# A change to a kernel

A Trainium2 kernel in raw Bass. Each change is traced through the code before it is run; then its result is given, and at the end why.

## The inputs

From the reference program:

~~~python
kernel_name = 'mk_adj_resnorm_d4_adj_128_6c685b'
~~~

The reference program's inputs, by name, type and shape:

~~~text
x: float32 [16, 1024, 128]
adj: float32 [16, 1024, 1024]
nodemask: int32 [16, 1024]
L0_gnn_U: float32 [128, 128]
L1_gnn_Wv: float32 [128, 128]
L1_gnn_bv: float32 [128]
L1_gnn_Wk: float32 [128, 128]
L1_gnn_bk: float32 [128]
L1_gnn_Wq: float32 [128, 128]
L1_gnn_bq: float32 [128]
L2_gnn_W: float32 [128, 128]
L2_gnn_a: float32 [4, 64]
L3_gnn_Wr1: float32 [128, 128]
L3_gnn_Wx1: float32 [128, 128]
L3_gnn_b1: float32 [128]
L3_gnn_g1: float32 [128]
L3_gnn_be1: float32 [128]
L3_gnn_Wr2: float32 [128, 128]
L3_gnn_Wx2: float32 [128, 128]
L3_gnn_b2: float32 [128]
L3_gnn_g2: float32 [128]
L3_gnn_be2: float32 [128]
L3_gnn_Wr3: float32 [128, 128]
L3_gnn_Wx3: float32 [128, 128]
L3_gnn_b3: float32 [128]
L3_gnn_g3: float32 [128]
L3_gnn_be3: float32 [128]
L3_gnn_Wl: float32 [384, 128]
L3_gnn_bl: float32 [128]
~~~

## The kernel

This version passes the check below. Parts that the changes do not touch are left out, as marked.

~~~python
from contextlib import ExitStack
import concourse.bass as bass
from concourse import mybir
G, N, D = 16, 1024, 128
P = 128
T = N // P
HALF = N // 2
HEADS = 4
DH = D // HEADS
EPS = 1e-5
BIG = 9.0e15
CLAMP = 9.0e13
SLOPE = 0.2
W32 = 32
CH = N // W32
QB = 2
GROUP = 4 * QB
MAGIC = 8388608.0
USES_START = ["xt", "y", "agg", "agg"]
def uses_of(first=False, last=False):
    u = ["x1t", "q", "k", "v", "s", "s"] + ([] if first else ["x3t"])
    for i in range(T):
        u += ["t"] + (["s"] if i + 2 < T else []) + ["o"]
    u += ([] if last else ["xt", "y"]) + ["x2t", "wh", "wh", "sj"] + ([] if last else ["agg", "agg"])
    return u + ["qa", "sj", "qa", "sj", "qa", "sj", "qa"]
USES = uses_of()
RING = 3
HEAD_SLOT = 3
PLAN = (2, 1, 1, 1, 1, 1, 1, 2, 1, 1, 0, 2, 2, 2, 2)
PLAN_LATE = (0, 0, 0, 0, 0, 0, 0, 0, 0, 2, 2, 4, 4, 4, 4)
# ... lines 31 to 45 stand in the diff
    f32, bf16, f16 = mybir.dt.float32, mybir.dt.bfloat16, mybir.dt.float16
    u8, i32 = mybir.dt.uint8, mybir.dt.int32
    ALU, ACT, AX = mybir.AluOpType, mybir.ActivationFunctionType, mybir.AxisListType
    V, A, PE, GP = nc.vector, nc.scalar, nc.tensor, nc.gpsimd
    x, adj, mask_rows, U0, Wv, bv, Wk, bk, Wq, bq, W2, a2 = S.inputs_0_to_2
    dilated, x3_dram, h_dram = S.dilated, S.x3_dram, S.h_dram
    ident, ident16, row0, eps_t = S.ident, S.ident16, S.row0, S.eps_t
    ctx = ExitStack()
    with ctx:
        def sb(name, shape, dt):
            return ctx.enter_context(nc.sbuf_tensor(name, shape, dt))
        def sem(name):
            return ctx.enter_context(nc.semaphore(name))
        bigI = sb("bigI", [P, P], bf16)
        ones0 = sb("ones0", [P, P], bf16)
        negbig = sb("negbig", [P, HALF], bf16)
# ... lines 62 to 68 left out
        adjb = [sb(f"adj{i}", [P, T, N], bf16) for i in range(2)]
        xns = [sb(f"xn{i}", [P, T, D], f32) for i in range(2)]
        xTs = [sb(f"xT{i}", [P, N], f32) for i in range(2)]
        pN = sb("pN", [P, 2, N], f32)
        wload = pN[:, 0, 0:4 * D].rearrange("p (i d) -> p i d", i=4)
        pT_qa = sb("pT_qa", [P, HEADS * T * 66], f32)
        pT = pT_qa[:, 0:2 * N].rearrange("p (i j c) -> p i j c", i=2, j=T)
        qa = pT_qa[:, :].rearrange("p (h t c) -> p h t c", h=HEADS, t=T)
        qT = sb("qT", [P, N], f32)
        kT = sb("kT", [P, N], f32)
        y3 = pN[:, :, :].rearrange("p i c -> p (i c)").bitcast(bf16)[:, 0:3 * T * (D + 1)]\
            .rearrange("p (s t c) -> p s t c", s=3, t=T)
        y_rest = kT[:, :].rearrange("p (t c) -> p t c", t=T)
        agg = qT[:, :].rearrange("p (t c) -> p t c", t=T)
# ... lines 83 to 87 left out
        rden = sb("rden", [P, T], f32)
# ... lines 89 to 91 left out
        mv = sb("mv", [P, T, 2], f32)
        std = sb("std", [P, T], f32)
        shift = sb("shift", [P, T], f32)
# ... lines 95 to 103 left out
        bias = sb("bias", [P, QB, CH], f32)
# ... lines 105 to 116 left out
        num, even_up, big, first, last, after = (small[:, i, :] for i in range(6))
# ... lines 118 to 129 left out
        ps = ctx.enter_context(nc.psum_tensor("ps", [P, SLOTS, N], f32))
# ... lines 131 to 137 left out
        full = {k: sem(f"{k}_in_psum") for k in counts(USES)}
        read = {k: sem(f"{k}_read") for k in counts(USES)}
        s_adj = [sem(f"adj{i}_loaded") for i in range(2)]
        s_x = [sem(f"x{i}_loaded") for i in range(2)]
        s_parts = sem("y_parts_ready")
# ... lines 143 to 145 left out
        s_shift = sem("shift_ready")
# ... lines 147 to 166 left out
        cn = counts(USES)
        def done(b, kind, i=0):
# ... lines 169 to 173 left out
        def nth(b, kind_count, i=0):
            return b * kind_count + (i + 1)
        block = ctx.enter_context(nc.Block())
        @block.sync
        def _(sp):
# ... lines 179 to 191 left out
            def graph(b, par, last=False, more=True):
                sp.wait_ge(s_xn, norm(b, 2, last))
                sp.dma_start(x3_dram[b].rearrange("(t p) d -> p t d", p=P), xns[par][:, :, :]).then_inc(s_xnst, 16)
                sp.wait_ge(read["x3t"], nth(b, 1))
                sp.dma_start(h_dram[0, b], xTs[par][:, :]).then_inc(s_hT, 16)
                if more:
                    sp.wait_ge(s_xnst, nth(b, 16, 15))
                    load(b + 2, par)
            def store_dilation(half):
                sp.wait_ge(s_dil, half + 1)
# ... lines 202 to 224 left out
        def _(gp):
# ... lines 226 to 234 left out
            gp.drain()
# ... lines 236 to 240 left out
            gp.drain()
            for q in range(4):
# ... lines 243 to 245 left out
                gp.drain()
# ... lines 247 to 249 left out
                gp.drain()
            GP.tensor_copy(ident16[:, :], ident[:, :])
            GP.tensor_scalar(bigI[:, :], ident[:, :], BIG, None, ALU.mult)
            gp.drain().then_inc(s_const, 1)
            def wait(semaphore, value):
                gp.wait_ge(semaphore, value)
                gp.sem_inc(s_turn, 1)
            def load_adj(b, par, first_one=False):
                if not first_one:
                    gp.wait_ge(s_used, (b - 1) * TILES2)
                gp.dma_start(adjb[par][:, :, :], adj[b].rearrange("(t p) c -> p t c", p=P)).then_inc(s_adj[par], 16)
            def load_dilation(half):
                for q in range(4):
                    for g in range(QB):
# ... lines 264 to 266 left out
                        gp.dma_start(mrow_i[32 * q:32 * q + 32, g, :], mask_rows[b]).then_inc(s_M, 16)
            def graph(b, par, more=True, second_half=False):
                for i in range(T):
                    wait(read["s"], done(b, "s", i))
                    GP.tensor_scalar(pN[:, i % 2, :], pN[:, i % 2, :], 1.0, None, ALU.min)
                    gp.drain().then_inc(s_clamped, 1)
                if second_half:
                    wait(s_Mst, 16 * GROUP)
                    load_dilation(1)
                wait(s_smax, nth(b, 1))
                GP.partition_all_reduce(gmax[:, :], smax[:, :], P, bass.bass_isa.ReduceOp.max).then_inc(s_gmax, 1)
                for h in range(HEADS):
                    for i in range(TP):
                        wait(s_sgn, nth(b, TILES2, T * h + i))
                        GP.tensor_tensor(sgn[:, i, :], sgn[:, i, :], adjb[par][:, i, :], ALU.mult)
                        gp.drain().then_inc(s_ind, 1)
                if more:
                    load_adj(b + 2, par)
# ... lines 285 to 298 left out
        def _(pe):
# ... lines 300 to 305 left out
            PE.matmul(ps[:, 1, 0:2 * HEADS], wt[:, 3, :], ablk[:, :], start=True, stop=True).then_inc(s_wa, 1)
            pe.wait_ge(s_wac, 1)
            def ring(b, uses, before):
                at = [0]
                def slot():
                    n = at[0]
                    at[0] += 1
                    if n >= RING:
                        pe.wait_ge(read[uses[n - RING]], done(b, uses[n - RING], number(uses, n - RING)))
                    elif before == USES_START:
                        pe.wait_ge(read["agg"], 2)
                    elif before:
                        m = max(m for m in range(len(before)) if m % RING == n)
                        pe.wait_ge(read[before[m]], done(b - 1, before[m], number(before, m)))
                    return ps[:, n % RING, :]
                return slot
            def transposes(slot, kind, src):
                o = slot()
                for t in range(T):
                    ins = PE.transpose(o[:, P * t:P * t + P], src[:, t, :], ident[:, :])
                ins.then_inc(full[kind], 1)
            def x_times_u(b, par, slot):
# ... lines 328 to 331 left out
                for t in range(T):
                    ins = PE.matmul(o[:, P * t:P * t + P], xTs[par][:, P * t:P * t + P], u0[:, :], start=True, stop=True)
                ins.then_inc(full["y"], 1)
            def aggregate(b, par, slot):
                pe.wait_ge(s_adj[par], half_of(b, par))
                pe.wait_ge(s_parts, nth(b, 1))
                for i in range(T):
                    if i % 4 == 0:
                        o = slot()
                    r = 256 * (i % 4)
                    for j in range(T):
                        w = adjb[par][:, j, P * i:P * i + P]
                        PE.matmul(o[:, r:r + 129], w, y3[:, 0, j, :], start=(j == 0), stop=False)
                        PE.matmul(o[:, r:r + 128], w, y3[:, 1, j, 0:D], start=False, stop=False)
                        ins = PE.matmul(o[:, r:r + 128], w, y3[:, 2, j, 0:D], start=False, stop=(j == T - 1))
                    if i % 4 == 3:
                        ins.then_inc(full["agg"], 1)
            def graph(b, par, before=USES, last=False):
                first = before == USES_START
                uses = uses_of(first, last)
# ... lines 352 to 355 left out
                for kind, w in (("q", 2), ("k", 1)):
                    o = slot()
                    pe.wait_ge(read["x1t"], nth(b, 1))
                    for c in range(2):
                        ins = PE.matmul(o[:, HALF * c:HALF * c + HALF], wt[:, w, :], xT[:, HALF * c:HALF * c + HALF],
# ... lines 361 to 363 left out
                for t in range(T):
                    PE.matmul(o[:, P * t:P * t + P], xT[:, P * t:P * t + P], wt[:, 0, :], start=True, stop=False)
                    ins = PE.matmul(o[:, P * t:P * t + P], row0[:, :], bvrow[:, :], start=False, stop=True)
# ... lines 367 to 477 left out
                def slot(kind):
                    n = uses.index(kind, at[0])
                    at[0] = n + 1
                    act.wait_ge(full[kind], done(b, kind, number(uses, n)))
                    return ps[:, n % RING, :]
# ... lines 483 to 591 left out
        def _(v):
# ... lines 593 to 712 left out
            def ring(b, uses):
                at = [0]
                def slot(kind):
                    n = uses.index(kind, at[0])
                    at[0] = n + 1
                    v.wait_ge(full[kind], done(b, kind, number(uses, n)))
                    return ps[:, n % RING, :]
# ... lines 720 to 728 left out
            def scale_and_shift(count):
                v.wait_ge(s_std, count)
# ... lines 731 to 733 left out
                v.drain().then_inc(s_shift, 1)
            def y_parts(slot):
# ... lines 736 to 739 left out
                V.tensor_tensor(y_rest, y, y3[:, 0, :, 0:D], ALU.subtract).then_inc(read["y"], 1)
# ... lines 741 to 745 left out
                V.tensor_copy(y3[:, 2, :, 0:D], y_rest).then_inc(s_parts, 1)
            def degrees(slot, c):
                a = slot("agg").rearrange("p (t d) -> p t d", t=4)
                V.reciprocal(odn[:, 4 * c:4 * c + 4], a[:, :, D]).then_inc(s_aggd, 1)
            def add_aggregate(b, xn):
                v.wait_ge(read["agg"], nth(b, 2, 1))
                V.tensor_tensor(xn[:, :, :], xn[:, :, :], agg, ALU.add)
            def graph(b, par, t0, plan=PLAN, first=False, last=False):
                pieces = [p for s in range(4) for p in dilation_pieces(t0 + s)]
                uses = uses_of(first, last)
# ... lines 756 to 768 left out
                def row_max(i):
                    V.reduce_max(mx[:, 0, i:i + 1], slot("s"), AX.X)
                    v.drain()
                    V.tensor_scalar(mx[:, 1, i:i + 1], mx[:, 0, i:i + 1], CLAMP, -1.0, ALU.min, ALU.mult).then_inc(s_nmx, 1)
                uses_of_o = [n for n, kind in enumerate(uses) if kind == "o"]
                def add_attended(i):
                    v.wait_ge(full["o"], done(b, "o", i))
# ... lines 776 to 794 left out
                v.wait_ge(read["wh"], nth(b, cn["wh"], 1))
# ... lines 796 to 818 left out
                def mask(h):
                    for i in range(TP, T):
                        v.wait_ge(s_sgn, nth(b, TILES2, T * h + i))
                        V.tensor_tensor(sgn[:, i, :], sgn[:, i, :], adjb[par][:, i, :], ALU.mult).then_inc(s_indv, 1)
                def combine(h):
                    v.wait_ge(s_used, nth(b, TILES2, T * h + T - 1))
                    o = ps[:, HEAD_SLOT, :].rearrange("p (t d) -> p t d", t=T)
                    v.wait_ge(read["qa"], done(b, "qa", h))
# ... lines 827 to 856 left out
            def start_half(half):
                v.wait_ge(s_M, 32 * GROUP * (half + 1))
# ... lines 859 to 873 left out
            with v.Fori(1, G // 4) as pair:
                for par in range(2):
                    graph(pair * 2 + par, par, pair * 8 + 4 * par)
# ... lines 877 to 879 left out
            with v.Fori(1, G // 4 - 1) as pair:
                for par in range(2):
                    graph(pair * 2 + (GROUP + par), par, pair * 8 + 4 * par)
            graph(G - 2, 0, CH - 8)
            graph(G - 1, 1, CH - 4, plan=PLAN_LAST, last=True)
            scale_and_shift(norm(G - 1, 2, True))
            v.drain().then_inc(s_dil, 1)
def layer_3(nc, S):
    f32, bf16, u8, i32 = mybir.dt.float32, mybir.dt.bfloat16, mybir.dt.uint8, mybir.dt.int32
    ALU, ACT, AX = mybir.AluOpType, mybir.ActivationFunctionType, mybir.AxisListType
    V, A, PE, GP = nc.vector, nc.scalar, nc.tensor, nc.gpsimd
    mask_tiles, blocks, Wl, bl = S.inputs_3
    ident, ident16, row0, eps_t = S.ident, S.ident16, S.row0, S.eps_t
    L = len(blocks)
    ctx = ExitStack()
    with ctx:
        def sb(name, shape, dt):
            return ctx.enter_context(nc.sbuf_tensor(name, shape, dt))
        def sem(name):
            return ctx.enter_context(nc.semaphore(name))
        wrx = sb("wrx", [P, L, 2 * D], f32)
        wrx_s = sb("wrx_s", [P, 2 * D], f32)
        wl = sb("wl", [P, L, D], f32)
        wl_s = sb("wl_s", [P, L, D], f32)
        brow = sb("brow", [P, L + 1, 2 * D], f32)
        gb = sb("gb", [P, L, 2], f32)
        crow = sb("crow", [P, 2 * D], f32)
        blrow = sb("blrow", [P, D], f32)
        mask_i = sb("mask_i", [P, G, T], i32)
        mf = sb("mf", [P, G, T], f32)
        ad = [sb(f"ad{i}", [P, T, N], bf16) for i in range(2)]
        adt = [sb(f"adt{i}", [P, T, N], bf16) for i in range(2)]
# ... lines 912 to 925 stand in the diff
        xo = [sb(f"xo{i}", [P, T, D], f32) for i in range(2)]
# ... lines 927 to 944 stand in the diff
        s_bns = sem("bn_std_ready")
        s_beta = sem("beta_ready")
        s_crow = sem("crow_in_psum")
        s_crowc = sem("crow_copied")
        s_pin = [sem(f"final{i}_loaded") for i in range(2)]
        s_pp = sem("projection_in_psum")
# ... lines 951 to 956 stand in the diff
            return g * count + (i + 1)
        def even(g, par):
            return g * 8 + (16 - 8 * par)
        def each_graph(eng, body):
            body(0, 0, True)
            body(1, 1, True)
# ... lines 963 to 968 stand in the diff
            sp.dma_start(mask_i[:, :, :], mask_tiles).then_inc(s_w, 16)
            for l, (Wr, Wx, b, g, be) in enumerate(blocks):
                sp.dma_start(wrx[:, l, 0:D], Wr).then_inc(s_w, 16)
                sp.dma_start(wrx[:, l, D:2 * D], Wx).then_inc(s_w, 16)
                sp.dma_start(wl[:, l, :], Wl[D * l:D * l + D, :]).then_inc(s_w, 16)
                sp.dma_start(gb[:, l, 0:1], g.rearrange("(d o) -> d o", o=1)).then_inc(s_w, 16)
                sp.dma_start(gb[:, l, 1:2], be.rearrange("(d o) -> d o", o=1)).then_inc(s_w, 16)
            sp.wait_ge(S.zeroed, 1)
            for l, (Wr, Wx, b, g, be) in enumerate(blocks):
                sp.dma_start(brow[0:1, l, D:2 * D], b.rearrange("(o d) -> o d", o=1)).then_inc(s_w, 16)
            sp.dma_start(brow[0:1, L, 0:D], bl.rearrange("(o d) -> o d", o=1)).then_inc(s_w, 16)
            for l in range(L):
# ... lines 981 to 1011 stand in the diff
                if not peeled:
                    final_store(b - 2, par)
            def final_store(b, par):
                sp.wait_ge(s_out, nth(b, 1))
                sp.dma_start(S.out[b].rearrange("(t p) d -> p t d", p=P), xo[par][:, :, :]).then_inc(s_st[par], 16)
            each_graph(sp, final)
            for par in range(2):
                final_store(G - 2 + par, par)
            for par in range(2):
                sp.wait_ge(s_st[par], 8 * G)
# ... lines 1022 to 1183 stand in the diff
                    V.reciprocal(nrm[:, :], nrm[:, :])
                    v.drain()
# ... lines 1186 to 1198 stand in the diff
                v.drain()
                V.tensor_tensor(bn[:, 4:5], bn[:, 0:1], bn[:, 0:1], ALU.mult)
                v.drain()
                V.tensor_tensor(bn[:, 2:3], bn[:, 1:2], bn[:, 4:5], ALU.subtract)
                v.drain().then_inc(s_bnv, 1)
                v.wait_ge(s_bns, l + 1)
                V.reciprocal(bn[:, 5:6], bn[:, 3:4])
                v.drain()
                V.tensor_tensor(bn[:, 5:6], bn[:, 5:6], gb[:, l, 0:1], ALU.mult)
                v.drain()
                V.tensor_tensor(bn[:, 6:7], bn[:, 0:1], bn[:, 5:6], ALU.mult)
                v.drain()
                V.tensor_tensor(bn[:, 6:7], gb[:, l, 1:2], bn[:, 6:7], ALU.subtract)
                v.drain()
                V.tensor_copy(betas[:, l, :], bn[:, 6:7].broadcast_to([P, P]))
                V.tensor_scalar(wl_s[:, l, :], wl[:, l, :], bn[:, 5:6], None, ALU.mult)
# ... lines 1215 to 1243 stand in the diff
                for t in range(T):
# ... lines 1245 to 1255 stand in the diff
    S.dilated = nc.dram_tensor("dilated", [G, N, N], u8, kind="Internal").ap()
    S.adt_dram = nc.dram_tensor("adt_dram", [G, P, T, N], bf16, kind="Internal").ap()
    S.x3_dram = nc.dram_tensor("x3_dram", [G, N, D], f32, kind="Internal").ap()
    S.h_dram = nc.dram_tensor("h_dram", [4, G, D, N], f32, kind="Internal").ap()
    with ExitStack() as ctx:
        S.ident = ctx.enter_context(nc.sbuf_tensor("ident", [P, P], f32))
        S.ident16 = ctx.enter_context(nc.sbuf_tensor("ident16", [P, P], bf16))
        S.row0 = ctx.enter_context(nc.sbuf_tensor("row0", [P, P], f32))
        S.eps_t = ctx.enter_context(nc.sbuf_tensor("eps_t", [P, 1], f32))
        S.zeroed = ctx.enter_context(nc.semaphore("bias_rows_zeroed"))
        layers_0_to_2(nc, S)
        layer_3(nc, S)
# ... lines 1268 to 1271 left out
def kernel(**inputs):
# ... lines 1273 to 1278 left out
    def give(name, a):
        arrays[name] = a
        ap[name] = nc.dram_tensor(name, a.shape, mybir.dt.from_np(a.dtype), kind="ExternalInput").ap()
# ... lines 1282 to 1288 left out
    out = nc.dram_tensor("out", (G, N, D), mybir.dt.float32, kind="ExternalOutput").ap()
    S = SimpleNamespace(out=out)
    S.inputs_0_to_2 = [ap[n] for n in ["x", "adj", "mask_rows"] + _NAMES[3:12]]
    S.inputs_3 = (ap["mask_tiles"], [[ap[f"L3_gnn_{w}{l}"] for w in ("Wr", "Wx", "b", "g", "be")] for l in (1, 2, 3)],
                  ap["L3_gnn_Wl"], ap["L3_gnn_bl"])
# ... lines 1294 to 1296 left out
~~~

## The check

Each version is built for the chip and then run in the instruction-level simulator with its race detector on. The run must end, and the outputs must be finite and agree with the reference within bounds. A version can fail by a data race, a semaphore race, a deadlock, NaN or inf, wrong values, a read of memory that it has not written, or a refusal by the build. The simulator fills memory that was never written with NaN and refuses most reads of bytes that still belong to an earlier tile.

## Change 1, to the kernel above

~~~diff
--- before.py
+++ after.py
@@ -31,15 +31,9 @@
 PLAN_LAST = PLAN[:9] + (3, 2, 2, 2)
 TILES2 = HEADS * T
 TP = 4
-USES_SAGE = ["adt"] * T + ["yz", "yz", "agg", "agg", "rt"]
-USES_SAGE_LATER = ["yz", "yz", "agg", "agg", "rt"]
 SLOTS = 4
 def counts(uses):
     return {kind: uses.count(kind) for kind in uses}
-def earlier_use(uses, n, slots=SLOTS):
-    if n >= slots:
-        return n - slots, False
-    return max(m for m in range(len(uses)) if m % slots == n % slots), True
 def number(uses, n):
     return uses[:n].count(uses[n])
 def layers_0_to_2(nc, S):
@@ -912,14 +906,18 @@
         hin = [sb(f"hin{i}", [P, L, N], f32) for i in range(2)]
         hout = [sb(f"hout{i}", [P, N], f32) for i in range(2)]
         rest = sb("rest3", [P, T, D], f32)
-        z = sb("z", [P, T, D], f32)
-        sq = sb("sq", [P, T, D], f32)
+        z = [sb(f"z{i}", [P, T, D], f32) for i in range(2)]
         junk = sb("junk", [P, N], f32)
-        y3 = sb("y33", [P, 3, T, D + 1], bf16)
+        y3 = [sb(f"y3{i}", [P, 3, T, D + 1], bf16) for i in range(2)]
+        ones3 = sb("ones3", [P, P], bf16)
+        crow3 = sb("crow3", [P, 2 * D], bf16)
+        crow16 = sb("crow16", [P, 3, 2 * D], bf16)
+        mcol = sb("mcol", [P, T], f32)
+        shift = sb("shift3", [P, T], f32)
         rden = sb("rden3", [P, T], f32)
         ss = sb("ss", [P, T], f32)
         nrm = sb("nrm", [P, T], f32)
-        sums = sb("sums", [P, 2, G], f32)
+        sums = sb("sums", [P, 2, 2 * G], f32)
         bn = sb("bn", [P, 8], f32)
         betas = sb("betas", [P, L, P], f32)
         x3 = [sb(f"x3{i}", [P, T, D], f32) for i in range(2)]
@@ -927,18 +925,31 @@
         stats = sb("stats3", [P, T, 6], f32)
         mv = sb("mv3", [P, T, 2], f32)
         std = sb("std3", [P, T], f32)
-        ps = ctx.enter_context(nc.psum_tensor("ps3", [P, SLOTS, N], f32))
-        cn = counts(USES_SAGE)
-        full = {k: sem(f"sage_{k}_in_psum") for k in cn}
-        read = {k: sem(f"sage_{k}_read") for k in cn}
+        ps = ctx.enter_context(nc.psum_tensor("ps3", [P, 4 * N], f32))
+        GROUPS = 3
+        RT_AT = 7 * HALF
+        def agg_at(i):
+            return HALF * (4 + i // 3) + (D + 1) * (i % 3)
+        def yz(c):
+            return ps[:, N * c:N * c + N].rearrange("p (t d) -> p t d", t=4)
+        full = {k: sem(f"sage_{k}_in_psum") for k in ("adt", "yz", "agg", "rt")}
+        s_adt_a = sem("adt_copied_by_scalar")
+        s_adt_v = sem("adt_copied_by_vector")
+        read_yz_a = sem("z_read")
+        read_yz_v = sem("y_read")
+        read_agg = sem("aggregate_read")
+        read_rt = sem("r_read")
         s_w = sem("sage_weights_loaded")
         s_ad = [sem(f"dilated{i}_loaded") for i in range(2)]
         s_adt = [sem(f"adt{i}_loaded") for i in range(2)]
         s_adts = [sem(f"adt{i}_stored") for i in range(2)]
         s_hin = [sem(f"h{i}_loaded") for i in range(2)]
         s_hs = [sem(f"h{i}_stored") for i in range(2)]
-        s_parts = sem("sage_y_parts_ready")
-        s_ss = sem("squares_summed")
+        s_y0 = sem("y_part_0_ready")
+        s_y1 = sem("y_part_1_ready")
+        s_y2 = sem("y_part_2_ready")
+        s_rest = sem("y_rest_ready")
+        s_z = sem("z_ready")
         s_nrm = sem("norms_ready")
         s_r = sem("r_ready")
         s_bnv = sem("bn_variance_ready")
@@ -951,6 +962,8 @@
         s_pr = sem("projection_read")
         s_var = sem("final_variance_ready")
         s_std = sem("final_std_ready")
+        s_read = sem("x3_read")
+        s_shift = sem("final_shift_ready")
         s_out = sem("out_ready")
         s_st = [sem(f"out{i}_stored") for i in range(2)]
         def nth(g, count, i=0):
@@ -963,6 +976,21 @@
             with eng.Fori(1, G // 2) as pair:
                 for par in range(2):
                     body(pair * 2 + par, par, False)
+        def pipelined(eng, body):
+            body(0, 0, start=True)
+            body(1, 1)
+            with eng.Fori(1, G // 2 - 1) as pair:
+                for par in range(2):
+                    body(pair * 2 + par, par)
+            body(G - 2, 0)
+            body(G - 1, 1, last=True)
+        def adt_tiles(eng, copy, b, par, start, which, done):
+            if not (isinstance(b, int) and b < 2):
+                eng.wait_ge(s_adts[par], even(b - 2, par))
+                eng.wait_ge(full["agg"], (b - 1) * GROUPS)
+            for j in range(which, T, 2):
+                eng.wait_ge(full["adt"], nth(b, T, j))
+                copy(adt[par][:, j, :], ps[:, N * which:N * which + N]).then_inc(done, 1)
         block = ctx.enter_context(nc.Block())
         @block.sync
         def _(sp):
@@ -981,31 +1009,29 @@
                 def graph(b, par, peeled):
                     g = b + l * G
                     if l > 0:
-                        sp.wait_ge(full["agg"], (g - 1) * cn["agg"])
-                        sp.dma_start(adt[par][:, :, :], S.adt_dram[b]).then_inc(s_adt[par], 16)
+                        sp.wait_ge(s_hs[par], even(g - G, par))
                     if l > 0 or not peeled:
-                        sp.wait_ge(full["yz"], (g - 1) * cn["yz"])
+                        sp.wait_ge(full["yz"], (g - 1) * 2)
                     sp.dma_start(hin[par][:, 0, :], S.h_dram[l, b]).then_inc(s_hin[par], 16)
                     if not peeled:
                         store(g - 2, b - 2, par)
                 def store(g, b, par):
                     if l == 0:
-                        sp.wait_ge(read["adt"], nth(g, cn["adt"], T - 1))
+                        sp.wait_ge(s_adt_a, nth(g, T // 2, T // 2 - 1))
+                        sp.wait_ge(s_adt_v, nth(g, T // 2, T // 2 - 1))
                         sp.dma_start(S.adt_dram[b], adt[par][:, :, :]).then_inc(s_adts[par], 16)
-                    sp.wait_ge(read["rt"], nth(g, 1))
+                    sp.wait_ge(read_rt, nth(g, 2, 1))
                     sp.dma_start(S.h_dram[l + 1, b], hout[par][:, :]).then_inc(s_hs[par], 16)
                 each_graph(sp, graph)
                 for par in range(2):
                     store(l * G + G - 2 + par, G - 2 + par, par)
-                for par in range(2):
-                    sp.wait_ge(s_hs[par], 8 * G * (l + 1))
-                    sp.wait_ge(s_adts[par], 8 * G)
             def final(b, par, peeled):
                 if not peeled:
                     sp.wait_ge(s_pp, b - 1)
-                    sp.wait_ge(s_out, b - 1)
+                    sp.wait_ge(s_read, b - 1)
                 else:
-                    sp.wait_ge(full["yz"], L * G * cn["yz"])
+                    sp.wait_ge(s_hs[par], even(L * G - 2 + par, par))
+                    sp.wait_ge(full["yz"], L * G * 2)
                 for l in range(L):
                     sp.dma_start(hin[par][:, l, :], S.h_dram[l + 1, b]).then_inc(s_pin[par], 16)
                 sp.dma_start(x3[par][:, :, :], S.x3_dram[b].rearrange("(t p) d -> p t d", p=P)).then_inc(s_pin[par], 16)
@@ -1022,162 +1048,237 @@
         @block.gpsimd
         def _(gp):
             GP.memset(brow[:, :, :], 0.0)
+            GP.memset(ones3[:, :], 0.0)
+            GP.memset(crow3[:, :], 0.0)
+            gp.drain()
+            for s in range(3):
+                GP.memset(ones3[32 * s:32 * s + 1, :], 1.0)
             gp.drain().then_inc(S.zeroed, 1)
             def graph(b, par, peeled):
                 if not peeled:
-                    gp.wait_ge(full["adt"], (b - 1) * cn["adt"])
+                    gp.wait_ge(full["adt"], (b - 1) * T)
                 gp.dma_start(ad[par][:, :, :], S.dilated[b].rearrange("(t p) c -> p t c", p=P)).then_inc(s_ad[par], 16)
             each_graph(gp, graph)
+            for l in range(1, L):
+                def later(b, par, peeled):
+                    gp.wait_ge(full["agg"], (b + (l * G - 1)) * GROUPS)
+                    gp.wait_ge(s_adts[par], even(b, par))
+                    gp.dma_start(adt[par][:, :, :], S.adt_dram[b]).then_inc(s_adt[par], 16)
+                each_graph(gp, later)
         @block.tensor
         def _(pe):
             pe.wait_ge(s_w, 16 * (1 + 5 * L + L + 1))
-            PE.matmul(ps[:, 0, 0:2 * D], row0[:, :], brow[:, 0, :], start=True, stop=True).then_inc(s_crow, 1)
+            pe.wait_ge(S.zeroed, 1)
+            PE.matmul(ps[:, 0:2 * D], row0[:, :], brow[:, 0, :], start=True, stop=True).then_inc(s_crow, 1)
             pe.wait_ge(s_crowc, 1)
             for l in range(L):
-                uses = USES_SAGE if l == 0 else USES_SAGE_LATER
-                def graph(b, par, peeled):
+                def transform(b, par, start):
                     g = b + l * G
-                    at = [0]
-                    def slot():
-                        n = at[0]
-                        at[0] += 1
-                        m, before = earlier_use(uses, n)
-                        kind = uses[m]
-                        if not before:
-                            pe.wait_ge(read[kind], nth(g, cn[kind], number(uses, m)))
-                        elif not (isinstance(b, int) and b == 0):
-                            pe.wait_ge(read[kind], nth(g - 1, cn[kind], number(uses, m)))
-                        return ps[:, slot_of(n), :]
-                    def slot_of(n):
-                        return n % SLOTS
                     if l == 0:
                         pe.wait_ge(s_ad[par], even(b, par))
                         for j in range(T):
-                            o = slot()
+                            if j >= 2:
+                                pe.wait_ge((s_adt_a, s_adt_v)[j % 2], nth(b, T // 2, j // 2 - 1))
+                            elif not start:
+                                pe.wait_ge(read_yz_a, nth(b - 1, 2, j))
+                                pe.wait_ge(read_yz_v, nth(b - 1, 2, j))
                             for i in range(T):
-                                ins = PE.matmul(o[:, P * i:P * i + P], ad[par][:, i, P * j:P * j + P], ident16[:, :],
-                                                start=True, stop=True)
+                                ins = PE.matmul(ps[:, (j % 2) * N + P * i:(j % 2) * N + P * i + P],
+                                                ad[par][:, i, P * j:P * j + P], ident16[:, :], start=True, stop=True)
                             ins.then_inc(full["adt"], 1)
                     pe.wait_ge(s_hin[par], even(g, par))
                     w = wrx[:, 0, :] if l == 0 else wrx_s[:, :]
-                    for t in range(T):
-                        if t % 4 == 0:
-                            o = slot()
-                        r = 256 * (t % 4)
-                        ins = PE.matmul(o[:, r:r + 256], hin[par][:, 0, P * t:P * t + P], w, start=True, stop=True)
-                        if t % 4 == 3:
-                            ins.then_inc(full["yz"], 1)
-                    if l == 0:
-                        pe.wait_ge(read["adt"], nth(b, cn["adt"], T - 1))
-                    else:
-                        pe.wait_ge(s_adt[par], even(b + (l - 1) * G, par))
-                    for i in range(T):
-                        if i % 4 == 0:
-                            o = slot()
+                    for c in range(2):
+                        if l == 0:
+                            pe.wait_ge((s_adt_a, s_adt_v)[c], nth(b, T // 2, T // 2 - 1))
+                        else:
+                            pe.wait_ge(read_yz_a, nth(g - 1, 2, c))
+                            pe.wait_ge(read_yz_v, nth(g - 1, 2, c))
+                        for t in range(4 * c, 4 * c + 4):
+                            o = ps[:, 2 * D * t:2 * D * t + 2 * D]
+                            PE.matmul(o, hin[par][:, 0, P * t:P * t + P], w, start=True, stop=False)
+                            ins = PE.matmul(o, ones3[:, :], crow3[:, :], start=False, stop=True)
+                        ins.then_inc(full["yz"], 1)
+                def transpose_half(b, par, half):
+                    g = b + l * G
+                    pe.wait_ge(s_r, nth(g, 1))
+                    if half == 1:
+                        pe.wait_ge(read_rt, nth(g, 2, 0))
+                    elif not (l == 0 and isinstance(b, int) and b == 0):
+                        pe.wait_ge(read_rt, g * 2)
+                    for t in range(4):
+                        ins = PE.transpose(ps[:, RT_AT + P * t:RT_AT + P * t + P], z[par][:, 4 * half + t, :], ident[:, :])
+                    ins.then_inc(full["rt"], 1)
+                def aggregate(b, par, tiles, start):
+                    g = b + l * G
+                    for i in tiles:
                         if i == 0:
-                            pe.wait_ge(s_parts, nth(g, 1))
-                        r = 256 * (i % 4)
+                            pe.wait_ge(s_y2, nth(g, 1))
+                            if l == 0:
+                                pe.wait_ge(s_adt_a, nth(b, T // 2, T // 2 - 1))
+                                pe.wait_ge(s_adt_v, nth(b, T // 2, T // 2 - 1))
+                            else:
+                                pe.wait_ge(s_adt[par], even(b + (l - 1) * G, par))
+                        if i % 3 == 0 and not (l == 0 and start):
+                            pe.wait_ge(read_agg, nth(g - 1, GROUPS, i // 3))
+                        r = agg_at(i)
                         for j in range(T):
                             wj = adt[par][:, j, P * i:P * i + P]
-                            PE.matmul(o[:, r:r + 129], wj, y3[:, 0, j, :], start=(j == 0), stop=False)
-                            PE.matmul(o[:, r:r + 128], wj, y3[:, 1, j, 0:D], start=False, stop=False)
-                            ins = PE.matmul(o[:, r:r + 128], wj, y3[:, 2, j, 0:D], start=False, stop=(j == T - 1))
-                        if i % 4 == 3:
+                            PE.matmul(ps[:, r:r + 129], wj, y3[par][:, 0, j, :], start=(j == 0), stop=False)
+                            PE.matmul(ps[:, r:r + 128], wj, y3[par][:, 1, j, 0:D], start=False, stop=False)
+                            ins = PE.matmul(ps[:, r:r + 128], wj, y3[par][:, 2, j, 0:D], start=False, stop=(j == T - 1))
+                        if i % 3 == 2 or i == T - 1:
                             ins.then_inc(full["agg"], 1)
-                    o = slot()
-                    pe.wait_ge(s_r, nth(g, 1))
-                    for t in range(T):
-                        ins = PE.transpose(o[:, P * t:P * t + P], z[:, t, :], ident[:, :])
-                    ins.then_inc(full["rt"], 1)
-                each_graph(pe, graph)
+                def graph(b, par, start=False, last=False):
+                    if not last:
+                        transform(b + 1, 1 - par, False)
+                    if not start:
+                        transpose_half(b - 1, 1 - par, 0)
+                    aggregate(b, par, range(3), start)
+                    if not start:
+                        transpose_half(b - 1, 1 - par, 1)
+                    aggregate(b, par, range(3, T), start)
+                transform(0, 0, True)
+                pipelined(pe, graph)
+                for half in range(2):
+                    transpose_half(G - 1, 1, half)
                 pe.wait_ge(s_beta, l + 1)
                 if l < L - 1:
-                    PE.matmul(ps[:, 0, 0:2 * D], betas[:, l, :], wrx[:, l + 1, :], start=True, stop=False)
-                    PE.matmul(ps[:, 0, 0:2 * D], row0[:, :], brow[:, l + 1, :], start=False, stop=True).then_inc(s_crow, 1)
+                    PE.matmul(ps[:, 0:2 * D], betas[:, l, :], wrx[:, l + 1, :], start=True, stop=False)
+                    PE.matmul(ps[:, 0:2 * D], row0[:, :], brow[:, l + 1, :], start=False, stop=True).then_inc(s_crow, 1)
                 else:
                     for m in range(L):
-                        PE.matmul(ps[:, 0, 0:D], betas[:, m, :], wl[:, m, :], start=(m == 0), stop=(m == L - 1))
-                    PE.matmul(ps[:, 1, 0:D], row0[:, :], brow[:, L, 0:D], start=True, stop=True).then_inc(s_crow, 1)
+                        PE.matmul(ps[:, 0:D], betas[:, m, :], wl[:, m, :], start=(m == 0), stop=(m == L - 1))
+                    PE.matmul(ps[:, N:N + D], row0[:, :], brow[:, L, 0:D], start=True, stop=True).then_inc(s_crow, 1)
                 pe.wait_ge(s_crowc, l + 2)
             def final(b, par, peeled):
                 pe.wait_ge(s_pin[par], even(b, par) * (L + 1))
                 if not peeled:
                     pe.wait_ge(s_pr, b - 1)
                 for t in range(T):
+                    o = ps[:, N * par + P * t:N * par + P * t + P]
                     for l in range(L):
-                        ins = PE.matmul(ps[:, par, P * t:P * t + P], hin[par][:, l, P * t:P * t + P], wl_s[:, l, :],
-                                        start=(l == 0), stop=(l == L - 1))
+                        PE.matmul(o, hin[par][:, l, P * t:P * t + P], wl_s[:, l, :], start=(l == 0), stop=False)
+                    ins = PE.matmul(o, ones3[:, :], crow3[:, 0:D], start=False, stop=True)
                 ins.then_inc(s_pp, 1)
             each_graph(pe, final)
         @block.scalar
         def _(act):
             for l in range(L):
-                uses = USES_SAGE if l == 0 else USES_SAGE_LATER
-                def graph(b, par, peeled):
+                def rounded(b, par, start):
                     g = b + l * G
                     if l == 0:
-                        if not peeled:
-                            act.wait_ge(s_adts[par], even(b - 2, par))
-                        for j in range(T):
-                            act.wait_ge(full["adt"], nth(b, cn["adt"], j))
-                            A.copy(adt[par][:, j, :], ps[:, j % SLOTS, :]).then_inc(read["adt"], 1)
-                    act.wait_ge(s_ss, nth(g, 1))
+                        adt_tiles(act, A.copy, b, par, start, 0, s_adt_a)
+                    if not (l == 0 and isinstance(b, int) and b < 2):
+                        act.wait_ge(full["agg"], (g - 1) * GROUPS)
+                    for c in range(2):
+                        act.wait_ge(full["yz"], nth(g, 2, c))
+                        A.copy(y3[par][:, 0, 4 * c:4 * c + 4, 0:D], yz(c)[:, :, 0:D]).then_inc(s_y0, 1)
+                def evacuated(b, par):
+                    g = b + l * G
+                    for c in range(2):
+                        act.wait_ge(read_yz_v, nth(g, 2, c))
+                        A.copy(z[par][:, 4 * c:4 * c + 4, :], yz(c)[:, :, D:2 * D]).then_inc(read_yz_a, 1)
+                    act.wait_ge(s_rest, nth(g, 2, 0))
+                    A.copy(y3[par][:, 1, :, 0:D], rest[:, :, :]).then_inc(s_y1, 1)
+                    act.wait_ge(s_rest, nth(g, 2, 1))
+                    A.copy(y3[par][:, 2, :, 0:D], rest[:, :, :]).then_inc(s_y2, 1)
+                def h_half(b, par, half, start=False):
+                    g = b + l * G
+                    if half == 0 and not (l == 0 and start):
+                        act.wait_ge(s_hs[par], even(g - 2, par))
+                    act.wait_ge(full["rt"], nth(g, 2, half))
+                    o = ps[:, RT_AT:RT_AT + HALF]
+                    at = bass.ds(b * 2 + half, 1)
+                    A.activation(hout[par][:, HALF * half:HALF * half + HALF], o, ACT.Copy, accum_out=sums[:, 0, at])
+                    A.activation(junk[:, 0:HALF], o, ACT.Square, accum_out=sums[:, 1, at])
+                    act.drain().then_inc(read_rt, 1)
+                def norms(b, par):
+                    g = b + l * G
+                    act.wait_ge(s_z, nth(g, 1))
+                    for t in range(T):
+                        A.activation(junk[:, P * t:P * t + P], z[par][:, t, :], ACT.Square, accum_out=ss[:, t:t + 1])
+                    act.drain()
                     A.activation(nrm[:, :], ss[:, :], ACT.Sqrt).then_inc(s_nrm, 1)
-                    if l > 0 or not peeled:
-                        act.wait_ge(s_hs[par], even(g - 2, par))
-                    act.wait_ge(full["rt"], nth(g, 1))
-                    o = ps[:, (len(uses) - 1) % SLOTS, :]
-                    A.activation(hout[par][:, :], o, ACT.Copy, accum_out=sums[:, 0, bass.ds(b, 1)])
-                    A.activation(junk[:, :], o, ACT.Square, accum_out=sums[:, 1, bass.ds(b, 1)])
-                    act.drain().then_inc(read["rt"], 1)
-                each_graph(act, graph)
+                def graph(b, par, start=False, last=False):
+                    if not last:
+                        rounded(b + 1, 1 - par, False)
+                    if not start:
+                        h_half(b - 1, 1 - par, 0, start=isinstance(b, int) and b < 3)
+                    if not start:
+                        h_half(b - 1, 1 - par, 1)
+                    if not last:
+                        evacuated(b + 1, 1 - par)
+                    norms(b, par)
+                rounded(0, 0, True)
+                evacuated(0, 0)
+                pipelined(act, graph)
+                for half in range(2):
+                    h_half(G - 1, 1, half)
                 act.wait_ge(s_bnv, l + 1)
                 A.activation(bn[:, 3:4], bn[:, 2:3], ACT.Sqrt, bias=eps_t[:, 0:1]).then_inc(s_bns, 1)
             def final(b, par, peeled):
                 act.wait_ge(s_var, nth(b, 1))
                 A.activation(std[:, :], mv[:, :, 1], ACT.Sqrt, bias=eps_t[:, 0:1]).then_inc(s_std, 1)
+                act.wait_ge(s_shift, nth(b, 1))
+                for t in range(T):
+                    A.activation(xo[par][:, t, :], xo[par][:, t, :], ACT.Identity, bias=shift[:, t:t + 1],
+                                 scale=rden[:, t:t + 1])
+                act.drain().then_inc(s_out, 1)
             each_graph(act, final)
         @block.vector
         def _(v):
-            V.memset(y3[:, 0, :, D:D + 1], 1.0)
+            for par in range(2):
+                V.memset(y3[par][:, 0, :, D:D + 1], 1.0)
             v.wait_ge(s_w, 16 * (1 + 5 * L + L + 1))
             V.tensor_copy(mf[:, :, :], mask_i[:, :, :])
-            v.wait_ge(s_crow, 1)
-            V.tensor_copy(crow[:, :], ps[:, 0, 0:2 * D])
-            v.drain().then_inc(s_crowc, 1)
+            def crow_parts(n, count):
+                v.wait_ge(s_crow, count)
+                for s in range(3):
+                    o = ps[:, 0:n] if s == 0 else crow[:, 0:n]
+                    V.tensor_copy(crow16[:, s, 0:n], o)
+                    v.drain()
+                    V.tensor_copy(crow3[32 * s:32 * s + 1, 0:n], crow16[32 * s:32 * s + 1, s, 0:n])
+                    if s < 2:
+                        V.tensor_tensor(crow[:, 0:n], o, crow16[:, s, 0:n], ALU.subtract)
+                    v.drain()
+            v.wait_ge(S.zeroed, 1)
+            crow_parts(2 * D, 1)
+            v.sem_inc(s_crowc, 1)
             for l in range(L):
-                uses = USES_SAGE if l == 0 else USES_SAGE_LATER
-                yz0, agg0 = uses.index("yz"), uses.index("agg")
-                def graph(b, par, peeled):
+                def remainders(b, par, start):
                     g = b + l * G
+                    if l == 0:
+                        adt_tiles(v, V.tensor_copy, b, par, start, 1, s_adt_v)
+                    if not (l == 0 and start):
+                        v.wait_ge(s_y2, g)
                     for c in range(2):
-                        v.wait_ge(full["yz"], nth(g, cn["yz"], c))
-                        o = ps[:, (yz0 + c) % SLOTS, :].rearrange("p (t d) -> p t d", t=4)
-                        rows = slice(4 * c, 4 * c + 4)
-                        V.tensor_tensor(rest[:, rows, :], o[:, :, 0:D], crow[:, 0:D].unsqueeze(1).broadcast_to([P, 4, D]), ALU.add)
-                        V.tensor_tensor(z[:, rows, :], o[:, :, D:2 * D], crow[:, D:2 * D].unsqueeze(1).broadcast_to([P, 4, D]), ALU.add)
-                        v.drain().then_inc(read["yz"], 1)
-                    for s in range(3):
-                        V.tensor_copy(y3[:, s, :, 0:D], rest[:, :, :])
+                        v.wait_ge(s_y0, nth(g, 2, c))
+                        V.tensor_tensor(rest[:, 4 * c:4 * c + 4, :], yz(c)[:, :, 0:D], y3[par][:, 0, 4 * c:4 * c + 4, 0:D],
+                                        ALU.subtract).then_inc(read_yz_v, 1)
+                    v.drain().then_inc(s_rest, 1)
+                    v.wait_ge(s_y1, nth(g, 1))
+                    V.tensor_tensor(rest[:, :, :], rest[:, :, :], y3[par][:, 1, :, 0:D], ALU.subtract)
+                    v.drain().then_inc(s_rest, 1)
+                def graph(b, par, start=False, last=False):
+                    g = b + l * G
+                    if not last:
+                        remainders(b + 1, 1 - par, False)
+                    v.wait_ge(read_yz_a, nth(g, 2, 1))
+                    for k in range(GROUPS):
+                        tiles = range(3 * k, min(3 * k + 3, T))
+                        v.wait_ge(full["agg"], nth(g, GROUPS, k))
+                        deg = ps[:, agg_at(3 * k):agg_at(3 * k) + 129 * len(tiles)].rearrange("p (t d) -> p t d", d=129)
+                        some = rden[:, tiles[0]:tiles[-1] + 1]
+                        V.tensor_scalar(some, deg[:, :, D], 1.0, None, ALU.max)
                         v.drain()
-                        if s < 2:
-                            V.tensor_tensor(rest[:, :, :], rest[:, :, :], y3[:, s, :, 0:D], ALU.subtract)
-                            v.drain()
-                    v.sem_inc(s_parts, 1)
-                    for c in range(2):
-                        v.wait_ge(full["agg"], nth(g, cn["agg"], c))
-                        o = ps[:, (agg0 + c) % SLOTS, :].rearrange("p (t d) -> p t d", t=4)
-                        V.tensor_scalar(rden[:, 4 * c:4 * c + 4], o[:, :, D], 1.0, None, ALU.max)
+                        V.reciprocal(some, some)
                         v.drain()
-                        V.reciprocal(rden[:, 4 * c:4 * c + 4], rden[:, 4 * c:4 * c + 4])
-                        v.drain()
-                        for t in range(4):
-                            m = 4 * c + t
-                            V.scalar_tensor_tensor(z[:, m, :], o[:, t, 0:D], rden[:, m:m + 1], z[:, m, :], ALU.mult, ALU.add)
-                        v.drain().then_inc(read["agg"], 1)
-                    V.tensor_tensor(sq[:, :, :], z[:, :, :], z[:, :, :], ALU.mult)
-                    v.drain()
-                    V.tensor_reduce(ss[:, :], sq[:, :, :], AX.X, ALU.add).then_inc(s_ss, 1)
+                        for t in tiles:
+                            V.scalar_tensor_tensor(z[par][:, t, :], ps[:, agg_at(t):agg_at(t) + D], rden[:, t:t + 1],
+                                                   z[par][:, t, :], ALU.mult, ALU.add)
+                        v.drain().then_inc(read_agg, 1)
+                    v.sem_inc(s_z, 1)
                     v.wait_ge(s_nrm, nth(g, 1))
                     V.tensor_scalar(nrm[:, :], nrm[:, :], 1e-12, None, ALU.max)
                     v.drain()
@@ -1186,13 +1287,11 @@
                     V.tensor_tensor(nrm[:, :], nrm[:, :], mf[:, bass.ds(b, 1), :].rearrange("p o t -> p (o t)"), ALU.mult)
                     v.drain()
                     for t in range(T):
-                        V.tensor_scalar(z[:, t, :], z[:, t, :], nrm[:, t:t + 1], 0.0, ALU.mult, ALU.max)
+                        V.tensor_scalar(z[par][:, t, :], z[par][:, t, :], nrm[:, t:t + 1], 0.0, ALU.mult, ALU.max)
                     v.drain().then_inc(s_r, 1)
-                def graph_in_order(b, par, peeled):
-                    graph(b, par, peeled)
-                    v.wait_ge(full["rt"], nth(b + l * G, 1))
-                each_graph(v, graph_in_order)
-                v.wait_ge(read["rt"], (l + 1) * G)
+                remainders(0, 0, True)
+                pipelined(v, graph)
+                v.wait_ge(read_rt, (l + 1) * G * 2)
                 V.tensor_reduce(bn[:, 0:2], sums[:, :, :], AX.X, ALU.add)
                 v.drain()
                 V.tensor_scalar(bn[:, 0:2], bn[:, 0:2], 1.0 / (G * N), None, ALU.mult)
@@ -1215,29 +1314,25 @@
                 if l < L - 1:
                     V.tensor_scalar(wrx_s[:, :], wrx[:, l + 1, :], bn[:, 5:6], None, ALU.mult)
                 v.drain().then_inc(s_beta, 1)
-                v.wait_ge(s_crow, l + 2)
-                V.tensor_copy(crow[:, 0:2 * D if l < L - 1 else D], ps[:, 0, 0:2 * D if l < L - 1 else D])
+                crow_parts(2 * D if l < L - 1 else D, l + 2)
                 if l == L - 1:
-                    V.tensor_copy(blrow[:, :], ps[:, 1, 0:D])
+                    V.tensor_copy(blrow[:, :], ps[:, N:N + D])
                 v.drain().then_inc(s_crowc, 1)
             def final(b, par, peeled):
                 xf = xo[par]
-                m = mf[:, bass.ds(b, 1), :].rearrange("p o t -> p (o t)").unsqueeze(2).broadcast_to([P, T, D])
+                V.tensor_copy(mcol[:, :], mf[:, bass.ds(b, 1), :].rearrange("p o t -> p (o t)"))
+                v.drain()
                 if not peeled:
                     v.wait_ge(s_st[par], even(b - 2, par))
                 v.wait_ge(s_pp, nth(b, 1))
                 v.wait_ge(s_pin[par], even(b, par) * (L + 1))
-                V.tensor_tensor(xf[:, :, :], ps[:, par, :].rearrange("p (t d) -> p t d", t=T),
-                                crow[:, 0:D].unsqueeze(1).broadcast_to([P, T, D]), ALU.add)
+                for t in range(T):
+                    V.scalar_tensor_tensor(xf[:, t, :], ps[:, N * par + P * t:N * par + P * t + P], mcol[:, t:t + 1],
+                                           blrow[:, :], ALU.mult, ALU.add)
                 v.drain().then_inc(s_pr, 1)
-                V.tensor_tensor(xf[:, :, :], xf[:, :, :], m, ALU.mult)
-                v.drain()
-                V.tensor_tensor(xf[:, :, :], xf[:, :, :], blrow[:, :].unsqueeze(1).broadcast_to([P, T, D]), ALU.add)
-                v.drain()
-                V.tensor_tensor(xf[:, :, :], xf[:, :, :], m, ALU.mult)
-                v.drain()
-                V.tensor_tensor(xf[:, :, :], xf[:, :, :], x3[par][:, :, :], ALU.add)
-                v.drain()
+                for t in range(T):
+                    V.scalar_tensor_tensor(xf[:, t, :], xf[:, t, :], mcol[:, t:t + 1], x3[par][:, t, :], ALU.mult, ALU.add)
+                v.drain().then_inc(s_read, 1)
                 for t in range(T):
                     V.bn_stats(stats[:, t, :], xf[:, t, :])
                 v.drain()
@@ -1245,11 +1340,12 @@
                     V.bn_aggr(mv[:, t, :], stats[:, t, :])
                 v.drain().then_inc(s_var, 1)
                 v.wait_ge(s_std, nth(b, 1))
+                if not (isinstance(b, int) and b == 0):
+                    v.wait_ge(s_out, b)
                 V.reciprocal(rden[:, :], std[:, :])
                 v.drain()
-                for t in range(T):
-                    V.tensor_scalar(xf[:, t, :], xf[:, t, :], mv[:, t, 0:1], rden[:, t:t + 1], ALU.subtract, ALU.mult)
-                v.drain().then_inc(s_out, 1)
+                V.scalar_tensor_tensor(shift[:, :], mv[:, :, 0], -1.0, rden[:, :], ALU.mult, ALU.mult)
+                v.drain().then_inc(s_shift, 1)
             each_graph(v, final)
 def build(nc, S):
     f32, bf16, u8 = mybir.dt.float32, mybir.dt.bfloat16, mybir.dt.uint8
~~~

### Trace

1. Hunks in order.
 - Constants: `USES_SAGE` lists and `earlier_use` go.
 - Allocations: `z` and `y3` become pairs; `ones3`, `crow3`, `crow16`, `mcol`, `shift` are new; `sq` goes; `sums` is [P,2,32].
 - PSUM: a flat `[P, 4 * N]`, with new semaphores per reader.
 - Helpers: `pipelined`, `adt_tiles`.
 - SP: the l>0 load of `adt` leaves, the layer-end waits on `s_hs` and `s_adts` leave, and an `s_hs` wait enters.
 - GP: writes `ones3`/`crow3`, and takes over the `adt` reload in `later`.
 - PE: split into `transform`, `transpose_half`, `aggregate`.
 - ACT: `rounded`, `evacuated`, `h_half`, `norms`.
 - DVE: `crow_parts`, `remainders`, new `graph`.
 - Final: bias by matmul, normalisation on ACT.

2. PSUM geometry. The tensor has 4096 fp32, 8 banks. `yz(c)` and the adt tiles share banks 0-1 (c=0, even j) and 2-3 (c=1, odd j). `agg_at` gives banks 4, 5, 6 with at most 387 of 512 columns. `RT_AT` = 3584, bank 7, four 128-wide transposes. No matmul crosses a bank: yz pieces are 256 wide. Does a later `start` destroy a group in the same bank? Each tile's group ends before the next starts, and the Trainium skill's PSUM page says `first_mm` clears bits, not data. Sums survive.

3. Bias matmul. `ones3` is 1 on rows 0, 32, 64; `crow3` holds bf16 parts on the same rows, zero elsewhere. `crow` is equal on all partitions, so row 32*s of `crow16` is a valid copy and its start partition matches. DVE waits `S.zeroed` before writing `crow3`; PE waits `s_crowc`. For l=2 only D columns are renewed, and final reads `crow3[:, 0:D]`. Values hold.

4. adt/yz handshake. PE j=2 waits `nth(b, 4, 0)`, the copy of j=0; j=0 and 1 wait for both readers of the earlier yz. yz c waits the last copy of its banks. ACT reads `yz(0)`, then DVE reads it after `s_y0`, then ACT again after `read_yz_v`; meanwhile the other engine is in the other two banks. No collision found.

5. `z` reuse. `evacuated(b + 1)` writes `z[1 - par]`, last used by graph b-1. ACT has already passed `full["rt"]` for both halves of b-1 in `h_half`. At a layer start the tail halves of G-1 were consumed. Closed. `y3[par]` is guarded by `full["agg"], (g - 1) * GROUPS`, and `rest` by `s_y2 >= g`.

6. Liveness. For b=2: PE `transform(3)` needs hin 3, issued by SP after `store(0)`, which needs `read_rt` 2, made during PE graph(1). ACT `rounded(3)` needs `s_adts[1]` of graph 1; SP issues that store before blocking on `read_rt` of graph 1. In the first loop trip `h_half(1)` waits even(-1,1) = -8+16-8 = 0, which passes. Last trip: h_half(15) waits even(13,1) = 112, seven stores. PE `transpose_half(b-1)` needs `s_r` from DVE graph(b-1), which needs norms(b-1), at the end of ACT graph(b-1). No cycle found.

7. `nrm`, `ss`, `junk`, `sums`: ACT waits `s_z`, set after DVE finished the earlier graph; `act.drain()` stands between `ss` and the Sqrt; the next layer's `sums` writes follow `s_bnv`. Counts 2*G per layer agree. Closed.

8. DRAM reads of h. SP waits `s_hs[par], even(g - G, par)`: g=16 gives 16, the store of h for b=0. Final waits even(46,0)=even(47,1)=384, all 24 stores per parity. The removed layer-end wait on `s_hs` is covered.

9. The removed `sp.wait_ge(s_adts[par], 8 * G)`. It covered two things: the DRAM copy being written, and SBUF `adt[par]` being free of its layer-0 stores. Does the new GP code cover both? It waits
 `gp.wait_ge(full["agg"], (b + (l * G - 1)) * GROUPS)`
 `gp.wait_ge(s_adts[par], even(b, par))`
 then writes `adt[par]`. For l=1, b=0: agg >= 45, meaning PE has read `adt[0]` for graph 14; `s_adts[0]` >= 16, meaning only graph 0's store has landed. The last reader of `adt[0]` by DMA is graph 14's store, `sp.dma_start(S.adt_dram[b], adt[par][:, :, :])`, whose completion brings `s_adts[0]` to 128.

10. Can anything else order store 14 before that reload? SP issues it after `store(13)`, which ends on `read_rt` of graph 13. That arrives after PE's `transpose_half(13, 1, 1)`, which comes before PE's remaining tiles 3 to 7 of aggregate 14. So the store starts around the time those 120 matmuls start and moves 2 MiB; the reload may start as soon as they finish. Aggregate 14 waits `s_y2`, `s_adt_a`, `s_adt_v`, `read_agg`, none of which follows the store's completion. No ACT or DVE wait asks for `s_adts` of graph 14: `adt_tiles` would ask only at b=16, which does not exist.

11. The same for b=1: agg >= 48 and `s_adts[1]` >= 16, against graph 15's store needing 128. SP issues that store only after `read_rt` of graph 14; aggregate 15 does not wait for it. Both are SBUF write-after-read pairs of two DMAs on different queues. The skill's DMA page says nothing orders such DMAs but a completion semaphore. The wait of 16 is met long before, so it orders nothing here. From l=1 on, reload against reload is ordered through PE, so only this boundary is exposed.

12. Final stage: `xo` waits `s_st`, `rden`/`shift` wait `s_out >= b`, `x3` waits `s_read`, and PSUM halves wait `s_pr`. Identity takes SBUF pointers; each `scalar_tensor_tensor` has at most one PSUM input. SBUF growth is some 9 KiB over a layer well under the limit.

13. Weighing. Values, counts and liveness trace clean. The one fault is the layer 0 to 1 reload of `adt[0]` and `adt[1]` against the stores of graphs 14 and 15. The missing order is certain in the code, though store and aggregation are of similar length, so a detector that needs real overlap could miss it. The forecast is a data race.

Verdict before the run: it fails with a data race (chance of passing: 22 in 100).

### Result

The version failed with a data race.

~~~text
RaceCondition: Single-core race (core 0)
WRITE(adt0) without proper synchronization with prior op READ(adt0) that updates adt0_stored to 128, but this WRITE only waited on adt0_stored >= 112. Both are SDMA packets (numbered per (queue, engine) ring, over the whole run, in the order their producers registered them): prior is packets on HWDGE queue of SP (qSPDynamicHW) engines 0,1,2,3,4,5,6,7,8,9,10,11,12,13,14,15 (#144 on engine 0); current is packets on SWDGE queue 0 (qPoolDynamic) engines 0,1,2,3,4,5,6,7,8,9,10,11,12,13,14,15 (#64 on engine 0): different DMA queues, and nothing but a waited semaphore orders packets across queues. Re [cut]
Prior Instruction I-25967 :  SP DMACopy wait:S[adt_copied_by_vector]>=60 out=[dt.bfloat16@adt_dram_set+14680064:[[8192, 128], [1, 8192]]] in=[dt.bfloat16@adt0_set:[[8192, 128], [1, 8192]]] queue=qSPDynamicHW mode=Copy oob_is_err=True cce_op=AluOpType.bypass single_packet=False ant_dge_precooked=True  update:S[adt0_stored]+=16
Current Instruction I-26273 :  PL DMACopy wait:S[adt0_stored]>=16 out=[dt.bfloat16@adt0_set:[[8192, 128], [1, 8192]]] in=[dt.bfloat16@adt_dram_set:[[8192, 128], [1, 8192]]] queue=qPoolDynamic mode=Copy oob_is_err=True cce_op=AluOpType.bypass single_packet=False ant_dge_precooked=False  update:S[adt0_loaded]+=16
~~~

## Trying a fix

Steps 9 to 11 found this. I-25967 is graph 14's layer-0 store, raising adt0_stored to 128; reload I-26273 waits only for 16. Printed text says 112; the message is cut. A reload needs 128, `8 * G`, on either parity, which also covers its DRAM source.

~~~diff
--- before.py
+++ after.py
@@ -1063,5 +1063,5 @@
                 def later(b, par, peeled):
                     gp.wait_ge(full["agg"], (b + (l * G - 1)) * GROUPS)
-                    gp.wait_ge(s_adts[par], even(b, par))
+                    gp.wait_ge(s_adts[par], 8 * G)
                     gp.dma_start(adt[par][:, :, :], S.adt_dram[b]).then_inc(s_adt[par], 16)
                 each_graph(gp, later)
~~~

Each parity has eight layer-0 stores of 16, so 128 means that every store has read its buffer and landed in DRAM. SP issues the last two stores without waiting for any reload, so no cycle arises, and layer 2 finds the count already met. The remaining risk is a second fault in layers 1 and 2 or the final stage that the stopped run never reached; the handshakes there trace clean. Chance of passing: 85 in 100.

The patched version passed the check.

The run confirms that the reload is ordered behind the stores; the patched version was not run on a chip. The patch cures the fault for both parities, though no run tested graph 15's pair alone. Each first reload waits for exactly the last store that reads its buffer, and later reloads find the count met. Only the overlap of those stores with the first reloads is given up, and that overlap was the fault. Pool keeps the reloads.

## Why change 1 failed

The deciding rule, from the message and the Trainium skill's DMA page, is that only a waited completion semaphore orders DMAs on different queues. Before the change, SP waited for all stores of both parities at the layer's end, with `sp.wait_ge(s_adts[par], 8 * G)`, and then issued the reloads itself. A chip may overwrite `adt[0]` while store 14 still reads it, spoiling `adt_dram[14]`; the damage itself is not run.

The trace in hindsight. Steps 9 and 10 decided it.

Step 11's "so only this boundary is exposed" holds, though for l = 1 the reloads b = 2 to 13 of the failing version ask `s_adts` for at most even(12, 0) = even(13, 1) = 112. Their `full["agg"]` wait follows layer 1's `transform(0, 0, True)`, which waits on `s_hin[0]` for a load that SP queued after stores 14 and 15. Within one ring a later packet's write comes after an earlier packet's read, so once that load has landed the two stores have read their buffers.

Step 6's "Last trip" is a slip: `h_half(15)` runs after `pipelined`, outside the loop. The first result settles step 13's doubt whether the detector would report the race. Graph 15's pair in step 11 is not named by the message, hence likely; the patched version covers it too. Step 3's equal rows in `crow` rest on `row0`, whose filling is left out, and step 12's space total was not added up.

To carry over. When a reload moves to another DMA queue and a layer-end drain is dropped, check the new wait against the last store that still reads the SBUF buffer, as well as the store that filled the DRAM block being loaded.
